# A change to a kernel

A Trainium2 kernel in raw Bass. Each change is traced through the code before it is run; then its result is given, and at the end why.

## The inputs

From the reference program:

~~~python
kernel_name = 'mk_xattn_seq_d1_seqx_r2_9a43aa'
~~~

The reference program's inputs, by name, type and shape:

~~~text
x: float32 [8, 512, 1024]
ctx_2048: float32 [8, 512, 1024]
mask_Bx1xSxS2_ff0: float32 [8, 1, 512, 512]
L0_xattn_Wq: float32 [1024, 1024]
L0_xattn_bq: float32 [1024]
L0_xattn_Wk: float32 [1024, 256]
L0_xattn_bk: float32 [256]
L0_xattn_Wv: float32 [1024, 256]
L0_xattn_bv: float32 [256]
L0_xattn_Wo: float32 [1024, 1024]
L0_xattn_bo: float32 [1024]
L0_xattn_gamma: float32 [1024]
L0_xattn_beta: float32 [1024]
~~~

## The kernel

This version passes the check below. Parts that the changes do not touch are left out, as marked.

~~~python
from contextlib import ExitStack
import concourse.bass as bass
from concourse import mybir
F32 = mybir.dt.float32
F32R = mybir.dt.float32r
ALU = mybir.AluOpType
ACT = mybir.ActivationFunctionType
P = 128
HIGHEST = 3.4028234e38
NG = 8
KD = 8
PV_PARTS = 1
BASE = {1: 256.32, 2: 463.56, 3: 671.62, 4: 879.00, 5: 1086.39, 6: 1293.78, 7: 1501.17}
PLACES = {
    "pro": {
        "x_load C": (0, 4),
        "x_turn C": (9.21, 9.85, 12.13, 13.42, 15.41, 16.34, 18.33, 20.91),
        "x_hi C": (9.97, 10.61, 12.89, 14.18, 16.17, 17.42, 19.09, 21.67),
        "x_lo C": (10.72, 12.01, 13.64, 14.93, 16.92, 19.5, 20.79, 22.42),
        "x_load X": (9.8, 15.6),
        "x_turn X": (22.64, 23.83, 25.27, 26.71, 29.87, 30.51, 32.18, 33.62),
        "x_hi X": (23.4, 24.65, 26.03, 27.47, 30.63, 31.88, 33.13, 34.38),
# ... lines 23 to 1011 left out
WINDOWS = {
# ... lines 1013 to 1019 left out
Y_TURN = {0: 2, 1: 2, 2: 3, 3: 3, 4: 3, 5: 4, 6: 4, 7: 5}
def kind_of(t, batches):
    return "pro" if t < 0 else "first" if t == 0 else "last" if t == batches - 1 else "mid"
def places_of(t, batches):
    return PLACES["second" if t == 1 else kind_of(t, batches)]
def tiles_in(t, batches):
    return [(x.rstrip("0123456789"), int(x[-1]), g) for g, xs in sorted(WINDOWS[kind_of(t, batches)].items())
            for x in xs.split()]
def depths(what, m):
    return {"h": range(4), "f": range(4, 6), "e": range(4, 8) if m < 4 else range(6, 8)}[what]
ROW_BLOCKS = ([("h", c, d) for c in range(2) for d in range(4)] + [("f", 1, 4), ("f", 1, 5)]
              + [("e", 0, 4), ("e", 0, 5), ("e", 0, 6), ("e", 1, 6), ("e", 0, 7), ("e", 1, 7)])
def steps(batches):
    entries = []
    for t in range(-1, batches):
        kind = kind_of(t, batches)
        at = places_of(t, batches)
        base = BASE[t] if kind in ("mid", "last") else 0.0
        def put(place, *entry):
            entries.append((base + place, len(entries), (t,) + entry))
        if t >= 0:
            for g in range(NG):
                put(at["stack"][g], "load_stack", g)
                for n in range(16):
                    for what in ("score", "max", "exp"):
                        put(at[what][g][n], what, g, n // 4, n % 4)
                for n in range(4):
                    put(at["turn"][g][n], "turn", g, n)
                    put(at["pv_out"][g][n], "pv_out", g, n)
                for n in range(PV_PARTS - 1):
                    put(at["pvp"][g][n], "pv", g, n)
                put(at["pv"][g], "pv", g, PV_PARTS - 1)
                for what in ("recip", "spread", "v_load", "sel", "rbc", "rbc_out", "norm"):
                    put(at[what][g], what, g)
                if kind != "last":
                    put(at["o_store"][g], "o_store", g)
            for st in range(4):
                put(at["mask"][st], "load_mask", st)
        for what in {"pro": "CX", "first": "CX", "mid": "OCX", "last": "OE"}[kind]:
# ... lines 1059 to 1068 left out
        for what, m, _ in tiles_in(t, batches):
# ... lines 1070 to 1091 left out
        for what in {"mid": "o", "last": "o"}.get(kind, ""):
# ... lines 1093 to 1113 left out
def attention_kernel(nc, x, ctx, mask, wq, bq, wk, bk, wv, bv, wo, bo, gamma, beta, out):
    B, L, D = x.shape
    S = ctx.shape[1]
    KV = wk.shape[1]
    HD = 32
    GH = D // KV
    LT = L // P
    NJ = S // 32
    SCALE = float(HD) ** -0.5
    EPS = 1e-6
    NB = B
    SLOTS = 11
    NW = 5
    assert (L, S, GH * HD, KV // HD, D // P) == (512, 512, P, NG, KD) and NB > 3
    STEPS = steps(NB)
    with ExitStack() as stack:
        def sb(name, shape, dt):
            return stack.enter_context(nc.sbuf_tensor(name, shape, dt))
        def sem(name):
            return stack.enter_context(nc.semaphore(name))
        def dram(name, shape, dt):
            return nc.dram_tensor(name, shape, dt, kind="Internal").ap()
# ... lines 1136 to 1140 left out
        o_d = dram("o_d", [NB * NG, P, L], F32)
        w_d = dram("w_d", [12, P, KD * P], F32)
        ident = sb("ident", [P, P], F32)
        pick = sb("pick", [P, HD], F32)
        bq_c = sb("bq_c", [P, NG], F32)
        bq_s = sb("bq_s", [P, NG], F32)
        bkv_c = sb("bkv_c", [P, 4], F32)
# ... lines 1148 to 1164 left out
        with nc.sbuf_tensor("w_raw", [P, NW, 2, KD // 2, P], F32) as w_raw:
# ... lines 1166 to 1170 left out
        x_t = sb("x_t", [P, 2, L], F32)
        part = sb("part", [P, 2, L], F32)
        part_hi = sb("part_hi", [P, 2, L], F32R)
        with nc.sbuf_tensor("first_c", [P, KD, 2, L], F32R) as first_c:
            pass
        turned_p = sb("turned_p", [P, NJ, GH, LT, 32], F32)
        probs = sb("probs", [P, 2, GH, S], F32)
        mask_l = sb("mask_l", [P, LT, S], F32)
        q_stack = [sb(f"q_stack{i}", [96, GH, L], F32R) for i in range(2)]
        k_stack = [sb(f"k_stack{i}", [96, S], F32R) for i in range(2)]
        v_all = sb("v_all", [P, 2, NJ * HD], F32)
        pv_sb = sb("pv_sb", [P, 4, L], F32)
        r_wide = sb("r_wide", [P, LT, GH, HD], F32)
        r_all = sb("r_all", [P, L], F32)
        o_sb = sb("o_sb", [P, L], F32)
        yT_sb = sb("yT_sb", [P, 2, L], F32)
        y_sb = sb("y_sb", [P, LT, D], F32)
        bank = [stack.enter_context(nc.psum_tensor(f"bank{i}", [P, 512], F32)) for i in range(8)]
        S_ps = bank[0:4]
        PV_ps = bank[4:8]
        C = bank[4:6]
        R_ps, Y_ps, O_ps = bank[6], bank[6], bank[7]
        consts_ready = sem("consts_ready")
        biases_in, bias_scaled = sem("biases_in"), sem("bias_scaled")
        relay_in = sem("relay_in")
# ... lines 1196 to 1200 left out
        x_turned, hi_done, lo_done = sem("x_turned"), sem("hi_done"), sem("lo_done")
        c_half = [sem("c_half0"), sem("c_half1")]
        c_full = [sem("c_full0"), sem("c_full1")]
        c_free = [sem("c_free0"), sem("c_free1")]
        part_hi_done, part_lo_done = sem("part_hi_done"), sem("part_lo_done")
        part_stored = [sem("part_stored0"), sem("part_stored1")]
        v_turned, v_in = sem("v_turned"), [sem("v_in0"), sem("v_in1")]
        mask_in = [sem(f"mask_in{i}") for i in range(4)]
        stack_in = [sem("stack_in0"), sem("stack_in1")]
        score_done, max_done, exp_done, turned = sem("score_done"), sem("max_done"), sem("exp_done"), sem("turned")
        pv_done, pv_out = sem("pv_done"), sem("pv_out")
        recip_done, spread_done = sem("recip_done"), sem("spread_done")
        rbc_done, rbc_out = sem("rbc_done"), sem("rbc_out")
        sel_done, normed, out_stored = sem("sel_done"), sem("normed"), sem("out_stored")
        rows_in, res_in = sem("rows_in"), sem("res_in")
        y_turned, y_added = sem("y_turned"), sem("y_added")
        y_stat, y_mv, y_std, y_rstd, y_mean = (sem(n) for n in ("y_stat", "y_mv", "y_std", "y_rstd", "y_mean"))
        w_used, bo_in, row_res = sem("w_used"), sem("bo_in"), sem("row_res")
        row_full, row_kept, row_biased, row_added = (sem(n) for n in ("row_full", "row_kept", "row_biased", "row_added"))
        end_added = sem("end_added")
        pv_out_v = sem("pv_out_v")
        row_mean_done, row_sq_done, row_std_done = sem("row_mean_done"), sem("row_sq_done"), sem("row_std_done")
        row_rstd_done, row_scaled = sem("row_rstd_done"), sem("row_scaled")
        z_cen, z_mul, z_done, z_stored = sem("z_cen"), sem("z_mul"), sem("z_done"), sem("z_stored")
        def wait(eng, s, n):
            if n > 0:
                eng.wait_ge(s, n)
        def direct(t, what):
            return t <= 0 or t == 1 and what == "q"
        TILE, HALF, WEIGHT, W_IN, PART, STORED, PASSED, NEW_IN_BANK = {}, {}, {}, {}, {}, {}, {}, set()
# ... lines 1231 to 1263 left out
        ROWS = [(e[2], e[3]) for e in STEPS if e[1] == "row" and e[4] == depths(e[2], e[3])[-1]]
        ROW = {x: n + 1 for n, x in enumerate(ROWS)}
        FULL = [x for x in ROWS if x[1] % 4 < 3]
        USES = [(e[2], e[3] // 4, e[4]) for e in STEPS if e[1] == "row" and e[3] % 4 == 3]
        KEPT = ROWS[:12]
# ... lines 1269 to 1271 left out
        WINDOW = {new[:3]: new[3] for new in NEW_IN_BANK}
        FIRST_TILES = [max(n for x, n in TILE.items() if x[0] == -1 and x[2] % 2 == c) for c in range(2)]
        BIASES_AT = [n for n, e in enumerate(STEPS) if e[1] == "w_load"][3] + 1
        CHUNKS = [(t, what, d) for t in range(-1, NB)
                  for what in {"pro": "CX", "first": "CX", "mid": "OCX", "last": "OE"}[kind_of(t, NB)]
                  for d in range(KD)]
        CHUNK = {x: n + 1 for n, x in enumerate(CHUNKS)}
        RING = CHUNKS[KD:]
        PLACE = {x: n for n, x in enumerate(RING)}
        THROUGH = [x for x in CHUNKS if x[1] != "E"]
        TURN = {x: n for n, x in enumerate(THROUGH)}
        def chunk_at(t, what, d):
            if (t, what) == (-1, "C"):
                return [first_c[:, d, i, :] for i in range(2)]
            n = PLACE[t, what, d] % SLOTS
            return [ring_hi[:, n, :], ring_lo[:, n, :]]
        def used_up(eng, t, what, d):
            n = PLACE.get((t, what, d), -1) - SLOTS
            if n >= 0:
                u, old, i = RING[n]
                last = {"C": (u, "kv", 3), "X": (u + 1, "q", 7), "O": (u, "o", 7)}[old]
                half_used(eng, last + (i // 4,))
        def tiles_until(t, g, c):
            return max(PASSED.get((u, w, c), 0) for u in range(t + 1) for w in range(NG) if (u, w) <= (t, g)) or FIRST_TILES[c]
        def half_used(eng, x):
            if x[1] == "b":
                eng.wait_ge(w_used, x[2] + 1)
                return
            eng.wait_ge((c_half, c_full)[x[3]][x[2] % 2], HALF[x])
        def x_no(t, what, d):
            return 16 * (t + 1) + {"C": 0, "X": 8}[what] + d + 1
        def v_no(t, m):
            return 2 * (t + 1) + m - 1
        def group(t, g):
            return NG * t + g
        def number(t, g, st, h):
            return 16 * group(t, g) + 4 * st + h
        def row_batch(t, what):
            return t if what == "e" else t - 1
        def source(t, what):
            return {"kv": (t, "C"), "Q": (t, "X"), "q": (t - 1, "X"), "o": (t, "O")}[what]
        def weight_id(what, m):
            return {"kv": 0, "q": 4, "Q": 4}[what] + m
        def queries_of(t, g):
            return (t, "q", g) if g >= 4 or t == 0 and g >= 1 else (t - 1, "Q", g)
        def y_before(t, g):
            return 0 if t == 0 else NG * (t - 1) + sum(1 for w in Y_TURN.values() if w <= g)
        def first_raw(what, half):
            return {("C", 0): probs[:, 0, :, :].rearrange("p h s -> p (h s)"),
                    ("C", 1): probs[:, 1, :, :].rearrange("p h s -> p (h s)"),
                    ("X", 0): pv_sb[:, :, :].rearrange("p r l -> p (r l)"),
                    ("X", 1): x_raw[:, :, :, :].rearrange("p b l f -> p (b l f)")}[what, half]\
                .rearrange("p (l f) -> p l f", f=128)
        def row_bank(what, m):
            return bank[m] if what == "e" else C[m % 2]
        LAST_ROWS = [x_raw[:, 0, :, :].rearrange("p l f -> p (l f)"), x_raw[:, 1, :, :].rearrange("p l f -> p (l f)"),
                     part[:, :, :].rearrange("p c l -> p (c l)"),
                     part_hi[:, :, :].bitcast(F32).rearrange("p c l -> p (c l)")]
        def row_made(eng, what, m):
            if m % 4 == 3:
                eng.wait_ge(w_used, USES.index((what, m // 4, depths(what, m)[-1])) + 1)
            else:
                eng.wait_ge(row_full, FULL.index((what, m)) + 1)
        def sums_bank(t, g):
            return S_ps[3] if (t, g) == (NB - 1, NG - 1) else R_ps
        block = stack.enter_context(nc.Block())
        @block.sync
        def _(sp):
            def load_x(t, what, p):
# ... lines 1341 to 1347 left out
                n = 8 * t + (4 if what == "X" else 0) + p
                sp.wait_ge(x_turned, 16 + max(0, 2 * (n - 1)))
                for r in range(4):
                    sp.dma_start(x_raw[32 * r:32 * (r + 1), p % 2, :, :],
                                 rows[:, :, 256 * r + 64 * p:256 * r + 64 * (p + 1)]).then_inc(x_in[p % 2], 16)
            def load_o(t, what, d):
                b = row_batch(t, what)
                n = TURN[t, what, d]
                sp.wait_ge(out_stored, 16 * (NG * b + d + 1))
                sp.wait_ge(lo_done, CHUNK[THROUGH[n - 2]])
                sp.dma_start(x_t[:, n % 2, :], o_d[NG * b + d]).then_inc(o_in[d % 2], 16)
            def load_mask(t, st):
                wait(sp, max_done, number(t - 1, NG - 1, st, 3) + 1)
                sp.dma_start(mask_l[:, st, :], mask[t, 0].rearrange("(a p) s -> p a s", p=P)[:, st, :])\
                  .then_inc(mask_in[st], 16)
            def rows_of(i):
                w, m = (wk, i) if i < 2 else (wv, i - 2) if i < 4 else (wq, i - 4)
                return [a[:, :, m * P:(m + 1) * P] for a in w.rearrange("(r k p) c -> r p k c", r=4, p=32)]
            def relay(i):
                to = w_d[i].rearrange("p (k c) -> p k c", k=KD)
                for r, rows in enumerate(rows_of(i)):
                    sp.dma_start(to[32 * r:32 * (r + 1), :, :], rows).then_inc(relay_in, 16)
# ... lines 1370 to 1393 left out
            def store_qk(t, what, m):
                sp.wait_ge(part_lo_done, PART[t, what, m])
                if what == "kv":
                    hi_dst, lo_dst, row = k_hi_d, k_lo_d, 2 * (t + 1) + m
                else:
                    hi_dst, lo_dst, row = q_hi_d, q_lo_d, NG * (t if what == "q" else t + 1) + m
                sp.dma_start(hi_dst[row], part_hi[:, m % 2, :].bitcast(F32)).then_inc(part_stored[m % 2], 16)
                sp.dma_start(lo_dst[row], part[:, m % 2, :]).then_inc(part_stored[m % 2], 16)
            def store_v(t, m):
                sp.wait_ge(v_turned, v_no(t, m))
                sp.dma_start(v_d[2 * (t + 1) + m - 2], part_hi[:, m % 2, :].bitcast(F32))\
                  .then_inc(part_stored[m % 2], 16)
            def load_stack(t, g):
                G = group(t, g)
# ... lines 1408 to 1418 left out
            def load_v(t, g):
                wait(sp, pv_done, group(t, g) - 1)
                sp.wait_ge(part_stored[g // 4], STORED[t - 1, "kv", 2 + g // 4][0])
                for r in range(4):
                    sp.dma_start(v_all[32 * r:32 * (r + 1), g % 2, :],
                                 v_d[2 * t + g // 4][HD * (g % 4):HD * (g % 4 + 1), :]).then_inc(v_in[g % 2], 16)
            for n, (t, *e) in enumerate(STEPS):
# ... lines 1426 to 1454 left out
                elif kind == "o_store":
                    G = group(t, e[1])
                    sp.wait_ge(normed, G + 1)
                    sp.dma_start(o_d[G], o_sb[:, :]).then_inc(out_stored, 16)
                elif kind == "res_load":
                    what, lt = e[1:]
                    b = row_batch(t, what)
                    wait(sp, z_stored, 64 * b)
                    sp.dma_start(y_sb[:, lt, :], x[b, lt * P:(lt + 1) * P, :]).then_inc(res_in, 16)
                elif kind == "row_res":
                    lt = e[1]
                    if lt < 2:
                        sp.wait_ge(x_turned, 16 * NB)
                    else:
                        for c in range(2):
# ... lines 1470 to 1475 left out
                elif kind == "z_store":
                    b, lt = row_batch(t, e[1]), e[2]
                    sp.wait_ge(z_done, LT * b + lt + 1)
                    sp.dma_start(out[b, lt * P:(lt + 1) * P, :], y_sb[:, lt, :]).then_inc(z_stored, 16)
            sp.wait_ge(z_stored, 64 * NB)
        @block.gpsimd
        def _(pool):
            nc.gpsimd.memset(ident[:, :], 0.0).then_inc(consts_ready, 1)
            nc.gpsimd.memset(pick[:, :], 0.0).then_inc(consts_ready, 1)
            nc.gpsimd.memset(eps_c[:, :], EPS).then_inc(consts_ready, 1)
            pool.wait_ge(consts_ready, 3)
            nc.gpsimd.affine_select(out=ident[:, :], in_=ident[:, :], compare_op=ALU.not_equal, fill=1.0, base=0,
                                    pattern=[[-1, P]], channel_multiplier=1).then_inc(consts_ready, 1)
            for c in range(4):
                pool.wait_ge(consts_ready, 4 + c)
                nc.gpsimd.affine_select(out=pick[:, :], in_=pick[:, :], compare_op=ALU.not_equal, fill=1.0,
                                        base=-32 * c, pattern=[[-1, HD]], channel_multiplier=1)\
                  .then_inc(consts_ready, 1)
            for t, *e in STEPS:
                kind = e[0]
                if kind == "w_lo":
                    n = WEIGHT[t, e[1], e[2], e[3]]
                    pool.wait_ge(w_hi_done, n + 1)
                    nc.gpsimd.tensor_tensor(w_sb[:, n % NW, 1, :, :], w_raw[:, n % NW, 1, :, :],
                                            w_sb[:, n % NW, 0, :, :].bitcast(F32), ALU.subtract).then_inc(w_lo_done, 1)
                elif kind == "lo":
                    what, m = e[1:]
                    c = m % 2
                    pool.wait_ge(part_hi_done, PART[t, what, m])
                    nc.gpsimd.tensor_tensor(part[:, c, :], part[:, c, :], part_hi[:, c, :].bitcast(F32), ALU.subtract)\
                      .then_inc(part_lo_done, 1)
                elif kind == "x_lo" and not (t == -1 and e[1] == "X") and e[1:] != ["E", 7]:
                    x = (t, e[1], e[2])
                    hi, lo = chunk_at(*x)
                    pool.wait_ge(hi_done, CHUNK[x])
                    nc.gpsimd.tensor_tensor(lo, o_sb[:, :] if e[1] == "E" else x_t[:, TURN[x] % 2, :], hi.bitcast(F32),
                                            ALU.subtract).then_inc(lo_done, 1)
                elif kind == "spread":
                    G = group(t, e[1])
                    pool.wait_ge(recip_done, G + 1)
                    wait(pool, rbc_done, G)
                    nc.gpsimd.tensor_copy(r_wide[:, :, :, :].rearrange("p a h d -> p (a h) d"),
                                          r_sums[:, :].rearrange("p (a o) -> p a o", o=1).broadcast_to([P, 16, HD]))\
# ... lines 1519 to 1545 left out
        def _(act):
            for t, *e in STEPS:
# ... lines 1548 to 1554 left out
                elif kind == "x_hi":
                    what, d = e[1:]
                    x = (t, what, d)
                    if what in "CX":
                        act.wait_ge(x_turned, x_no(*x))
                    elif what == "O":
                        act.wait_ge(o_in[d % 2], 16 * (4 * row_batch(t, what) + d // 2 + 1))
                    else:
                        act.wait_ge(normed, group(t, d) + 1)
                    used_up(act, *x)
                    nc.scalar.activation(chunk_at(*x)[0], o_sb[:, :] if what == "E" else x_t[:, TURN[x] % 2, :],
                                         ACT.Copy).then_inc(hi_done, 1)
                elif kind == "keep":
                    what, m = e[1:]
                    c = m % 2
                    if (t, what, m) == (-1, "kv", 0):
                        act.wait_ge(biases_in, 64)
                        nc.scalar.mul(bq_s[:, :], bq_c[:, :], SCALE).then_inc(bias_scaled, 1)
                        act.wait_ge(bias_scaled, 1)
# ... lines 1574 to 1588 left out
                elif kind == "exp":
                    g, st, h = e[1:]
                    n = number(t, g, st, h)
                    i = 4 * st + h
                    act.wait_ge(max_done, n + 1)
                    nc.scalar.activation(probs[:, st % 2, h, :], probs[:, st % 2, h, :], ACT.Exp, scale=-1.0,
                                         bias=shift[:, g % 2, i:i + 1], accum_out=sums[:, g % 2, i:i + 1])\
                      .then_inc(exp_done, 1)
                elif kind == "pv_out" and not (group(t, e[1]) == NG * NB - 1 and e[2] >= 2):
                    g, r = e[1:]
                    G = group(t, g)
                    if r == 0:
                        act.wait_ge(pv_done, G + 1)
                        if G:
                            act.wait_ge(sel_done, G)
                        else:
                            act.wait_ge(x_turned, 12)
                    nc.scalar.activation(pv_sb[:, r, :], PV_ps[r][:, :], ACT.Copy).then_inc(pv_out, 1)
                elif kind == "rbc_out":
                    G = group(t, e[1])
                    act.wait_ge(rbc_done, G + 1)
                    wait(act, normed, G)
                    nc.scalar.activation(r_all[:, :], sums_bank(t, e[1])[:, :], ACT.Copy).then_inc(rbc_out, 1)
                elif kind == "root":
                    act.wait_ge(y_mv, LT * (row_batch(t, e[1]) + 1))
                    nc.scalar.activation(std[:, :], mean_var[:, :, 1], ACT.Sqrt, bias=eps_c[:, :]).then_inc(y_std, 1)
                elif kind == "z":
                    what, lt = e[1:]
                    act.wait_ge(y_mean, row_batch(t, what) + 1)
                    nc.scalar.activation(y_sb[:, lt, :], y_sb[:, lt, :], ACT.Identity, scale=rstd[:, lt:lt + 1],
                                         bias=minus_mean[:, lt:lt + 1]).then_inc(z_cen, 1)
# ... lines 1620 to 1639 left out
        def _(dve):
            for t, *e in STEPS:
                kind = e[0]
                if kind == "x_turn":
# ... lines 1644 to 1654 left out
                    if n >= 2:
                        dve.wait_ge(lo_done, CHUNK[THROUGH[n - 2]])
                    nc.vector.transpose(x_t[:, n % 2, :].rearrange("p (l c) -> p l c", c=32), rows)\
                      .then_inc(x_turned, 1)
                elif kind == "pv_out" and group(t, e[1]) == NG * NB - 1 and e[2] >= 2:
                    r = e[2]
                    if r == 2:
                        dve.wait_ge(pv_done, NG * NB)
                        dve.wait_ge(sel_done, NG * NB - 1)
                    nc.vector.tensor_copy(pv_sb[:, r, :], PV_ps[r][:, :]).then_inc(pv_out_v, 1)
                elif kind == "x_lo" and (t == -1 and e[1] == "X" or e[1:] == ["E", 7]):
                    x = (t, e[1], e[2])
                    hi, lo = chunk_at(*x)
                    dve.wait_ge(hi_done, CHUNK[x])
                    nc.vector.tensor_tensor(lo, o_sb[:, :] if e[1] == "E" else x_t[:, TURN[x] % 2, :], hi.bitcast(F32),
                                            ALU.subtract).then_inc(lo_done, 1)
                elif kind == "v_turn":
                    m = e[1]
                    dve.wait_ge(c_free[m % 2], TILE[t, "kv", m])
                    nc.vector.transpose(part_hi[:, m % 2, :].bitcast(F32), part[:, m % 2, :]).then_inc(v_turned, 1)
                elif kind == "max":
                    g, st, h = e[1:]
# ... lines 1677 to 1688 left out
                elif kind == "turn":
                    g, st = e[1:]
                    G = group(t, g)
# ... lines 1692 to 1700 left out
                elif kind == "recip":
                    g = e[1]
                    G = group(t, g)
                    dve.wait_ge(exp_done, 16 * (G + 1))
                    wait(dve, spread_done, G)
                    nc.vector.reciprocal(r_sums[:, :], sums[:, g % 2, :]).then_inc(recip_done, 1)
                elif kind == "norm":
                    g = e[1]
                    G = group(t, g)
                    dve.wait_ge(sel_done, G + 1)
                    dve.wait_ge(rbc_out, G + 1)
                    if t == NB - 1 and g > 0:
                        dve.wait_ge(lo_done, CHUNK[t, "E", g - 1])
                    else:
                        wait(dve, out_stored, 16 * G)
                    nc.vector.tensor_tensor(o_sb[:, :], O_ps[:, :], r_all[:, :], ALU.mult).then_inc(normed, 1)
                elif kind == "row_add" and e[1] == "e":
                    what, m = e[1:]
                    lt, c = m % 4, m // 4
# ... lines 1720 to 1765 left out
                elif kind == "rstd":
                    b = row_batch(t, e[1])
                    dve.wait_ge(y_std, b + 1)
                    nc.vector.reciprocal(rstd[:, :], std[:, :]).then_inc(y_rstd, 1)
                    dve.wait_ge(y_rstd, b + 1)
                    nc.vector.scalar_tensor_tensor(out=minus_mean[:, :], in0=mean_var[:, :, 0], scalar=-1.0,
                                                   in1=rstd[:, :], op0=ALU.mult, op1=ALU.mult).then_inc(y_mean, 1)
        @block.tensor
        def _(pe):
            pe.wait_ge(consts_ready, 8)
            def project(t, what, m, a, b):
                c = m % 2
                x = (t, what, m)
                half = a // 12
                if a == 0:
                    wait(pe, c_free[c], TILE[x] - 1)
                    if x in WINDOW and group(t, WINDOW[x]) > 0:
                        pe.wait_ge(pv_out, 4 * (group(t, WINDOW[x]) - 1) + c + 1)
                if a % 12 == 0:
                    pe.wait_ge(w_lo_done, WEIGHT[x + (half,)] + 1)
                n_w = WEIGHT[x + (half,)] % NW
                for n in range(a, b):
                    d, third = n // 3, n % 3
                    src = source(t, what) + (d,)
                    if third == 0 and m == 0:
                        pe.wait_ge(lo_done, CHUNK[src])
                    hi, lo = chunk_at(*src)
                    mm = nc.tensor.matmul(C[c][:, :], w_sb[:, n_w, (1, 0, 0)[third], d % 4, :], (hi, lo, hi)[third],
                                          start=(n == 0), stop=(n == 23))
                if b % 12 == 0:
                    mm.then_inc((c_half, c_full)[half][c], 1)
            def project_rows(t, what, m, d):
                lt, c = m % 4, m // 4
                steps_ = depths(what, m)
                n = WEIGHT[t, "b", ROW_BLOCKS.index((what, c, d)), 0]
                if d == steps_[0]:
                    if what == "e":
                        if m < 3:
                            pe.wait_ge(max_done, number(t, NG - 1, 3, m) + 1)
                        elif m == 3:
                            pe.wait_ge(rbc_out, NG * NB)
                        elif m < 6:
                            pe.wait_ge(pv_out, 4 * (NG * NB - 1) + m - 3)
                        elif m == 6:
                            pe.wait_ge(pv_out_v, 1)
                        else:
                            pe.wait_ge(normed, NG * NB)
                    else:
                        at = ROW[what, m] - 2
                        if at > 0:
                            pe.wait_ge(row_kept, at)
                        else:
                            pe.wait_ge(c_free[m % 2], TILE[t, "o", 6 + m])
                        if m in (0, 1) or m == 4 or m == 5:
                            g = 7 if what == "f" else 5 + c
                            pe.wait_ge(pv_out, 4 * (group(t, g) - 1) + m % 2 + 1)
                pe.wait_ge(lo_done, CHUNK[t, "E", d])
                pe.wait_ge(w_lo_done, n + 1)
                hi, lo = (a[:, P * lt:P * (lt + 1)] for a in chunk_at(t, "E", d))
# ... lines 1825 to 1829 left out
            for t, *e in STEPS:
# ... lines 1831 to 1840 left out
                elif kind == "score":
# ... lines 1842 to 1844 left out
                    if st == 0 and h == 0:
                        pe.wait_ge(stack_in[b], 96 * (4 * t + g // 2 + 1))
                    wait(pe, max_done, n - 3)
                    nc.tensor.matmul(S_ps[h][:, :], q_stack[b][:, h, st * P:(st + 1) * P], k_stack[b][:, :],
                                     start=True, stop=True).then_inc(score_done, 1)
                elif kind == "pv":
                    g, n = e[1:]
                    G = group(t, g)
                    if n == 0:
                        pe.wait_ge(turned, 4 * (G + 1))
                        pe.wait_ge(v_in[g % 2], 64 * (4 * t + g // 2 + 1))
                        for c in range(2):
                            pe.wait_ge(c_free[c], tiles_until(t, g, c))
                        if t == NB - 1 and g >= 5:
                            pe.wait_ge(row_kept, 4 * (g - 4))
                        wait(pe, normed, G)
                        if g in Y_TURN.values():
                            wait(pe, y_added, y_before(t, g))
                    for jj in range(4 * n // PV_PARTS, 4 * (n + 1) // PV_PARTS):
                        for c in range(4):
                            for r in range(4):
                                j = 4 * jj + c
                                mm = nc.tensor.matmul(PV_ps[r][32 * c:32 * (c + 1), :],
                                                      v_all[32 * r:32 * (r + 1), g % 2, HD * j:HD * (j + 1)],
                                                      turned_p[32 * r:32 * (r + 1), j, :, :, :]
                                                      .rearrange("p h a c -> p (h a c)"),
                                                      start=(jj == 0), stop=(jj == 3))
                    if n == PV_PARTS - 1:
                        mm.then_inc(pv_done, 1)
                elif kind == "sel":
                    G = group(t, e[1])
                    if G < NG * NB - 1:
                        pe.wait_ge(pv_out, 4 * (G + 1))
                    else:
                        pe.wait_ge(pv_out, 4 * G + 2)
                        pe.wait_ge(pv_out_v, 2)
                    for h in range(GH):
                        mm = nc.tensor.matmul(O_ps[HD * h:HD * (h + 1), :]
                                              .rearrange("p (a r c) -> p r a c", a=LT, r=4), pick[:, :],
                                              pv_sb[:, :, P * h:P * (h + 1)].rearrange("p r (a c) -> p r a c", c=32),
                                              start=True, stop=True)
                    mm.then_inc(sel_done, 1)
                elif kind == "rbc":
                    G = group(t, e[1])
                    pe.wait_ge(spread_done, G + 1)
                    to = sums_bank(t, e[1])
                    if to is not R_ps:
                        pe.wait_ge(max_done, 16 * NG * NB)
                    for a in range(LT):
                        mm = nc.tensor.transpose(to[:, a * P:(a + 1) * P],
                                                 r_wide[:, a, :, :].rearrange("p h d -> p (h d)"), ident[:, :])
                    mm.then_inc(rbc_done, 1)
                elif kind == "y_turn":
                    what, m = e[1:]
                    n = KD * row_batch(t, what) + m
                    pe.wait_ge(c_free[m % 2], TILE[t, what, m])
                    pe.wait_ge(rbc_out, group(t, Y_TURN[m]))
                    if m > 0:
                        pe.wait_ge(y_added, n)
                    for a in range(LT):
                        mm = nc.tensor.transpose(Y_ps[:, a * P:(a + 1) * P], yT_sb[:, m % 2, a * P:(a + 1) * P],
                                                 ident[:, :])
                    mm.then_inc(y_turned, 1)
_INS = ["x", "ctx_2048", "mask_Bx1xSxS2_ff0", "L0_xattn_Wq", "L0_xattn_bq", "L0_xattn_Wk", "L0_xattn_bk",
        "L0_xattn_Wv", "L0_xattn_bv", "L0_xattn_Wo", "L0_xattn_bo", "L0_xattn_gamma", "L0_xattn_beta"]
def kernel(**inputs):
# ... lines 1911 to 1916 left out
    for name in _INS:
        a = _np.ascontiguousarray(inputs[name])
        arrays[f"in_{name}_dram"] = a
        args.append(nc.dram_tensor(f"in_{name}_dram", a.shape, _mybir.dt.from_np(a.dtype), kind="ExternalInput").ap())
    shape = inputs["x"].shape
    args.append(nc.dram_tensor("out_0_dram", shape, _mybir.dt.float32, kind="ExternalOutput").ap())
# ... lines 1923 to 1926 left out
~~~

## The check

Each version is built for the chip and then run in the instruction-level simulator with its race detector on. The run must end, and the outputs must be finite and agree with the reference within bounds. A version can fail by a data race, a semaphore race, a deadlock, NaN or inf, wrong values, a read of memory that it has not written, or a refusal by the build. The simulator fills memory that was never written with NaN and refuses most reads of bytes that still belong to an earlier tile.

## Change 1, to the kernel above

~~~diff
--- before.py
+++ after.py
@@ -1,3 +1,4 @@
+import itertools
 from contextlib import ExitStack
 import concourse.bass as bass
 from concourse import mybir
@@ -9,7 +10,7 @@
 HIGHEST = 3.4028234e38
 NG = 8
 KD = 8
-PV_PARTS = 1
+NORM_BEHIND = 4.2
 BASE = {1: 256.32, 2: 463.56, 3: 671.62, 4: 879.00, 5: 1086.39, 6: 1293.78, 7: 1501.17}
 PLACES = {
     "pro": {
@@ -1043,14 +1044,15 @@
                 for n in range(16):
                     for what in ("score", "max", "exp"):
                         put(at[what][g][n], what, g, n // 4, n % 4)
+                put(at["turn"][g][3] - 0.02, "recip", g)
+                put(at["turn"][g][3] - 0.01, "spread", g)
                 for n in range(4):
                     put(at["turn"][g][n], "turn", g, n)
-                    put(at["pv_out"][g][n], "pv_out", g, n)
-                for n in range(PV_PARTS - 1):
-                    put(at["pvp"][g][n], "pv", g, n)
-                put(at["pv"][g], "pv", g, PV_PARTS - 1)
-                for what in ("recip", "spread", "v_load", "sel", "rbc", "rbc_out", "norm"):
-                    put(at[what][g], what, g)
+                put(at["pv"][g] - 0.02, "rbc", g)
+                put(at["pv"][g] - 0.01, "rbc_out", g)
+                put(at["pv"][g], "pv", g)
+                put(at["pv"][g] + NORM_BEHIND, "norm", g)
+                put(at["v_load"][g], "v_load", g)
                 if kind != "last":
                     put(at["o_store"][g], "o_store", g)
             for st in range(4):
@@ -1141,7 +1143,6 @@
         o_d = dram("o_d", [NB * NG, P, L], F32)
         w_d = dram("w_d", [12, P, KD * P], F32)
         ident = sb("ident", [P, P], F32)
-        pick = sb("pick", [P, HD], F32)
         bq_c = sb("bq_c", [P, NG], F32)
         bq_s = sb("bq_s", [P, NG], F32)
         bkv_c = sb("bkv_c", [P, 4], F32)
@@ -1179,17 +1180,16 @@
         q_stack = [sb(f"q_stack{i}", [96, GH, L], F32R) for i in range(2)]
         k_stack = [sb(f"k_stack{i}", [96, S], F32R) for i in range(2)]
         v_all = sb("v_all", [P, 2, NJ * HD], F32)
-        pv_sb = sb("pv_sb", [P, 4, L], F32)
         r_wide = sb("r_wide", [P, LT, GH, HD], F32)
         r_all = sb("r_all", [P, L], F32)
-        o_sb = sb("o_sb", [P, L], F32)
+        o_sb = sb("o_sb", [P, 2, L], F32)
         yT_sb = sb("yT_sb", [P, 2, L], F32)
         y_sb = sb("y_sb", [P, LT, D], F32)
-        bank = [stack.enter_context(nc.psum_tensor(f"bank{i}", [P, 512], F32)) for i in range(8)]
-        S_ps = bank[0:4]
-        PV_ps = bank[4:8]
+        S_ps = [stack.enter_context(nc.psum_tensor(f"bank{i}", [P, 512], F32)) for i in range(4)]
+        O_ps = stack.enter_context(nc.psum_tensor("o_bank", [P, 4, 512], F32))
+        bank = S_ps + [O_ps[:, i, :] for i in range(4)]
         C = bank[4:6]
-        R_ps, Y_ps, O_ps = bank[6], bank[6], bank[7]
+        Y_ps, R_ps = bank[6], bank[7]
         consts_ready = sem("consts_ready")
         biases_in, bias_scaled = sem("biases_in"), sem("bias_scaled")
         relay_in = sem("relay_in")
@@ -1208,17 +1208,16 @@
         mask_in = [sem(f"mask_in{i}") for i in range(4)]
         stack_in = [sem("stack_in0"), sem("stack_in1")]
         score_done, max_done, exp_done, turned = sem("score_done"), sem("max_done"), sem("exp_done"), sem("turned")
-        pv_done, pv_out = sem("pv_done"), sem("pv_out")
+        pv_done = sem("pv_done")
         recip_done, spread_done = sem("recip_done"), sem("spread_done")
         rbc_done, rbc_out = sem("rbc_done"), sem("rbc_out")
-        sel_done, normed, out_stored = sem("sel_done"), sem("normed"), sem("out_stored")
+        normed, out_stored = sem("normed"), [sem("out_stored0"), sem("out_stored1")]
         rows_in, res_in = sem("rows_in"), sem("res_in")
         y_turned, y_added = sem("y_turned"), sem("y_added")
         y_stat, y_mv, y_std, y_rstd, y_mean = (sem(n) for n in ("y_stat", "y_mv", "y_std", "y_rstd", "y_mean"))
         w_used, bo_in, row_res = sem("w_used"), sem("bo_in"), sem("row_res")
         row_full, row_kept, row_biased, row_added = (sem(n) for n in ("row_full", "row_kept", "row_biased", "row_added"))
         end_added = sem("end_added")
-        pv_out_v = sem("pv_out_v")
         row_mean_done, row_sq_done, row_std_done = sem("row_mean_done"), sem("row_sq_done"), sem("row_std_done")
         row_rstd_done, row_scaled = sem("row_rstd_done"), sem("row_scaled")
         z_cen, z_mul, z_done, z_stored = sem("z_cen"), sem("z_mul"), sem("z_done"), sem("z_stored")
@@ -1319,7 +1318,7 @@
         def first_raw(what, half):
             return {("C", 0): probs[:, 0, :, :].rearrange("p h s -> p (h s)"),
                     ("C", 1): probs[:, 1, :, :].rearrange("p h s -> p (h s)"),
-                    ("X", 0): pv_sb[:, :, :].rearrange("p r l -> p (r l)"),
+                    ("X", 0): y_sb[:, 0:2, :].rearrange("p r l -> p (r l)"),
                     ("X", 1): x_raw[:, :, :, :].rearrange("p b l f -> p (b l f)")}[what, half]\
                 .rearrange("p (l f) -> p l f", f=128)
         def row_bank(what, m):
@@ -1332,8 +1331,6 @@
                 eng.wait_ge(w_used, USES.index((what, m // 4, depths(what, m)[-1])) + 1)
             else:
                 eng.wait_ge(row_full, FULL.index((what, m)) + 1)
-        def sums_bank(t, g):
-            return S_ps[3] if (t, g) == (NB - 1, NG - 1) else R_ps
         block = stack.enter_context(nc.Block())
         @block.sync
         def _(sp):
@@ -1353,7 +1350,7 @@
             def load_o(t, what, d):
                 b = row_batch(t, what)
                 n = TURN[t, what, d]
-                sp.wait_ge(out_stored, 16 * (NG * b + d + 1))
+                sp.wait_ge(out_stored[d % 2], 16 * ((NG * b + d) // 2 + 1))
                 sp.wait_ge(lo_done, CHUNK[THROUGH[n - 2]])
                 sp.dma_start(x_t[:, n % 2, :], o_d[NG * b + d]).then_inc(o_in[d % 2], 16)
             def load_mask(t, st):
@@ -1455,10 +1452,12 @@
                 elif kind == "o_store":
                     G = group(t, e[1])
                     sp.wait_ge(normed, G + 1)
-                    sp.dma_start(o_d[G], o_sb[:, :]).then_inc(out_stored, 16)
+                    sp.dma_start(o_d[G], o_sb[:, G % 2, :]).then_inc(out_stored[G % 2], 16)
                 elif kind == "res_load":
                     what, lt = e[1:]
                     b = row_batch(t, what)
+                    if b == 0:
+                        sp.wait_ge(x_turned, 12)
                     wait(sp, z_stored, 64 * b)
                     sp.dma_start(y_sb[:, lt, :], x[b, lt * P:(lt + 1) * P, :]).then_inc(res_in, 16)
                 elif kind == "row_res":
@@ -1481,16 +1480,10 @@
         @block.gpsimd
         def _(pool):
             nc.gpsimd.memset(ident[:, :], 0.0).then_inc(consts_ready, 1)
-            nc.gpsimd.memset(pick[:, :], 0.0).then_inc(consts_ready, 1)
             nc.gpsimd.memset(eps_c[:, :], EPS).then_inc(consts_ready, 1)
-            pool.wait_ge(consts_ready, 3)
+            pool.wait_ge(consts_ready, 2)
             nc.gpsimd.affine_select(out=ident[:, :], in_=ident[:, :], compare_op=ALU.not_equal, fill=1.0, base=0,
                                     pattern=[[-1, P]], channel_multiplier=1).then_inc(consts_ready, 1)
-            for c in range(4):
-                pool.wait_ge(consts_ready, 4 + c)
-                nc.gpsimd.affine_select(out=pick[:, :], in_=pick[:, :], compare_op=ALU.not_equal, fill=1.0,
-                                        base=-32 * c, pattern=[[-1, HD]], channel_multiplier=1)\
-                  .then_inc(consts_ready, 1)
             for t, *e in STEPS:
                 kind = e[0]
                 if kind == "w_lo":
@@ -1508,7 +1501,7 @@
                     x = (t, e[1], e[2])
                     hi, lo = chunk_at(*x)
                     pool.wait_ge(hi_done, CHUNK[x])
-                    nc.gpsimd.tensor_tensor(lo, o_sb[:, :] if e[1] == "E" else x_t[:, TURN[x] % 2, :], hi.bitcast(F32),
+                    nc.gpsimd.tensor_tensor(lo, o_sb[:, e[2] % 2, :] if e[1] == "E" else x_t[:, TURN[x] % 2, :], hi.bitcast(F32),
                                             ALU.subtract).then_inc(lo_done, 1)
                 elif kind == "spread":
                     G = group(t, e[1])
@@ -1562,7 +1555,7 @@
                     else:
                         act.wait_ge(normed, group(t, d) + 1)
                     used_up(act, *x)
-                    nc.scalar.activation(chunk_at(*x)[0], o_sb[:, :] if what == "E" else x_t[:, TURN[x] % 2, :],
+                    nc.scalar.activation(chunk_at(*x)[0], o_sb[:, d % 2, :] if what == "E" else x_t[:, TURN[x] % 2, :],
                                          ACT.Copy).then_inc(hi_done, 1)
                 elif kind == "keep":
                     what, m = e[1:]
@@ -1594,21 +1587,11 @@
                     nc.scalar.activation(probs[:, st % 2, h, :], probs[:, st % 2, h, :], ACT.Exp, scale=-1.0,
                                          bias=shift[:, g % 2, i:i + 1], accum_out=sums[:, g % 2, i:i + 1])\
                       .then_inc(exp_done, 1)
-                elif kind == "pv_out" and not (group(t, e[1]) == NG * NB - 1 and e[2] >= 2):
-                    g, r = e[1:]
-                    G = group(t, g)
-                    if r == 0:
-                        act.wait_ge(pv_done, G + 1)
-                        if G:
-                            act.wait_ge(sel_done, G)
-                        else:
-                            act.wait_ge(x_turned, 12)
-                    nc.scalar.activation(pv_sb[:, r, :], PV_ps[r][:, :], ACT.Copy).then_inc(pv_out, 1)
                 elif kind == "rbc_out":
                     G = group(t, e[1])
                     act.wait_ge(rbc_done, G + 1)
                     wait(act, normed, G)
-                    nc.scalar.activation(r_all[:, :], sums_bank(t, e[1])[:, :], ACT.Copy).then_inc(rbc_out, 1)
+                    nc.scalar.activation(r_all[:, :], R_ps[:, :], ACT.Copy).then_inc(rbc_out, 1)
                 elif kind == "root":
                     act.wait_ge(y_mv, LT * (row_batch(t, e[1]) + 1))
                     nc.scalar.activation(std[:, :], mean_var[:, :, 1], ACT.Sqrt, bias=eps_c[:, :]).then_inc(y_std, 1)
@@ -1656,17 +1639,11 @@
                         dve.wait_ge(lo_done, CHUNK[THROUGH[n - 2]])
                     nc.vector.transpose(x_t[:, n % 2, :].rearrange("p (l c) -> p l c", c=32), rows)\
                       .then_inc(x_turned, 1)
-                elif kind == "pv_out" and group(t, e[1]) == NG * NB - 1 and e[2] >= 2:
-                    r = e[2]
-                    if r == 2:
-                        dve.wait_ge(pv_done, NG * NB)
-                        dve.wait_ge(sel_done, NG * NB - 1)
-                    nc.vector.tensor_copy(pv_sb[:, r, :], PV_ps[r][:, :]).then_inc(pv_out_v, 1)
                 elif kind == "x_lo" and (t == -1 and e[1] == "X" or e[1:] == ["E", 7]):
                     x = (t, e[1], e[2])
                     hi, lo = chunk_at(*x)
                     dve.wait_ge(hi_done, CHUNK[x])
-                    nc.vector.tensor_tensor(lo, o_sb[:, :] if e[1] == "E" else x_t[:, TURN[x] % 2, :], hi.bitcast(F32),
+                    nc.vector.tensor_tensor(lo, o_sb[:, e[2] % 2, :] if e[1] == "E" else x_t[:, TURN[x] % 2, :], hi.bitcast(F32),
                                             ALU.subtract).then_inc(lo_done, 1)
                 elif kind == "v_turn":
                     m = e[1]
@@ -1707,13 +1684,16 @@
                 elif kind == "norm":
                     g = e[1]
                     G = group(t, g)
-                    dve.wait_ge(sel_done, G + 1)
+                    dve.wait_ge(pv_done, G + 1)
                     dve.wait_ge(rbc_out, G + 1)
-                    if t == NB - 1 and g > 0:
-                        dve.wait_ge(lo_done, CHUNK[t, "E", g - 1])
+                    if t == NB - 1 and g > 1:
+                        dve.wait_ge(lo_done, CHUNK[t, "E", g - 2])
                     else:
-                        wait(dve, out_stored, 16 * G)
-                    nc.vector.tensor_tensor(o_sb[:, :], O_ps[:, :], r_all[:, :], ALU.mult).then_inc(normed, 1)
+                        wait(dve, out_stored[G % 2], 16 * (G // 2))
+                    rows = "p (a r c) -> p r a c"
+                    nc.vector.tensor_tensor(o_sb[:, G % 2, :].rearrange(rows, a=LT, r=4),
+                                            O_ps[:, :, 0:P].rearrange("p r (a c) -> p r a c", a=LT),
+                                            r_all[:, :].rearrange(rows, a=LT, r=4), ALU.mult).then_inc(normed, 1)
                 elif kind == "row_add" and e[1] == "e":
                     what, m = e[1:]
                     lt, c = m % 4, m // 4
@@ -1772,7 +1752,7 @@
                                                    in1=rstd[:, :], op0=ALU.mult, op1=ALU.mult).then_inc(y_mean, 1)
         @block.tensor
         def _(pe):
-            pe.wait_ge(consts_ready, 8)
+            pe.wait_ge(consts_ready, 3)
             def project(t, what, m, a, b):
                 c = m % 2
                 x = (t, what, m)
@@ -1780,7 +1760,7 @@
                 if a == 0:
                     wait(pe, c_free[c], TILE[x] - 1)
                     if x in WINDOW and group(t, WINDOW[x]) > 0:
-                        pe.wait_ge(pv_out, 4 * (group(t, WINDOW[x]) - 1) + c + 1)
+                        pe.wait_ge(normed, group(t, WINDOW[x]))
                 if a % 12 == 0:
                     pe.wait_ge(w_lo_done, WEIGHT[x + (half,)] + 1)
                 n_w = WEIGHT[x + (half,)] % NW
@@ -1800,14 +1780,8 @@
                 n = WEIGHT[t, "b", ROW_BLOCKS.index((what, c, d)), 0]
                 if d == steps_[0]:
                     if what == "e":
-                        if m < 3:
+                        if m < 4:
                             pe.wait_ge(max_done, number(t, NG - 1, 3, m) + 1)
-                        elif m == 3:
-                            pe.wait_ge(rbc_out, NG * NB)
-                        elif m < 6:
-                            pe.wait_ge(pv_out, 4 * (NG * NB - 1) + m - 3)
-                        elif m == 6:
-                            pe.wait_ge(pv_out_v, 1)
                         else:
                             pe.wait_ge(normed, NG * NB)
                     else:
@@ -1818,7 +1792,7 @@
                             pe.wait_ge(c_free[m % 2], TILE[t, "o", 6 + m])
                         if m in (0, 1) or m == 4 or m == 5:
                             g = 7 if what == "f" else 5 + c
-                            pe.wait_ge(pv_out, 4 * (group(t, g) - 1) + m % 2 + 1)
+                            pe.wait_ge(normed, group(t, g))
                 pe.wait_ge(lo_done, CHUNK[t, "E", d])
                 pe.wait_ge(w_lo_done, n + 1)
                 hi, lo = (a[:, P * lt:P * (lt + 1)] for a in chunk_at(t, "E", d))
@@ -1848,57 +1822,38 @@
                     nc.tensor.matmul(S_ps[h][:, :], q_stack[b][:, h, st * P:(st + 1) * P], k_stack[b][:, :],
                                      start=True, stop=True).then_inc(score_done, 1)
                 elif kind == "pv":
-                    g, n = e[1:]
+                    g = e[1]
                     G = group(t, g)
-                    if n == 0:
-                        pe.wait_ge(turned, 4 * (G + 1))
-                        pe.wait_ge(v_in[g % 2], 64 * (4 * t + g // 2 + 1))
-                        for c in range(2):
-                            pe.wait_ge(c_free[c], tiles_until(t, g, c))
-                        if t == NB - 1 and g >= 5:
-                            pe.wait_ge(row_kept, 4 * (g - 4))
-                        wait(pe, normed, G)
-                        if g in Y_TURN.values():
-                            wait(pe, y_added, y_before(t, g))
-                    for jj in range(4 * n // PV_PARTS, 4 * (n + 1) // PV_PARTS):
-                        for c in range(4):
-                            for r in range(4):
-                                j = 4 * jj + c
-                                mm = nc.tensor.matmul(PV_ps[r][32 * c:32 * (c + 1), :],
-                                                      v_all[32 * r:32 * (r + 1), g % 2, HD * j:HD * (j + 1)],
-                                                      turned_p[32 * r:32 * (r + 1), j, :, :, :]
-                                                      .rearrange("p h a c -> p (h a c)"),
-                                                      start=(jj == 0), stop=(jj == 3))
-                    if n == PV_PARTS - 1:
-                        mm.then_inc(pv_done, 1)
-                elif kind == "sel":
-                    G = group(t, e[1])
-                    if G < NG * NB - 1:
-                        pe.wait_ge(pv_out, 4 * (G + 1))
-                    else:
-                        pe.wait_ge(pv_out, 4 * G + 2)
-                        pe.wait_ge(pv_out_v, 2)
-                    for h in range(GH):
-                        mm = nc.tensor.matmul(O_ps[HD * h:HD * (h + 1), :]
-                                              .rearrange("p (a r c) -> p r a c", a=LT, r=4), pick[:, :],
-                                              pv_sb[:, :, P * h:P * (h + 1)].rearrange("p r (a c) -> p r a c", c=32),
-                                              start=True, stop=True)
-                    mm.then_inc(sel_done, 1)
+                    pe.wait_ge(turned, 4 * (G + 1))
+                    pe.wait_ge(v_in[g % 2], 64 * (4 * t + g // 2 + 1))
+                    for c in range(2):
+                        pe.wait_ge(c_free[c], tiles_until(t, g, c))
+                    if t == NB - 1 and g >= 5:
+                        pe.wait_ge(row_kept, 4 * (g - 4))
+                    if g in Y_TURN.values():
+                        wait(pe, y_added, y_before(t, g))
+                    pe.wait_ge(rbc_out, G + 1)
+                    wait(pe, normed, G)
+                    for j in range(NJ):
+                        for h, r in itertools.product(range(GH), range(4)):
+                            mm = nc.tensor.matmul(O_ps[32 * h:32 * (h + 1), r, 0:P],
+                                                  v_all[32 * r:32 * (r + 1), g % 2, HD * j:HD * (j + 1)],
+                                                  turned_p[32 * r:32 * (r + 1), j, h, :, :].rearrange("p a c -> p (a c)"),
+                                                  start=(j == 0), stop=(j == NJ - 1))
+                    mm.then_inc(pv_done, 1)
                 elif kind == "rbc":
                     G = group(t, e[1])
                     pe.wait_ge(spread_done, G + 1)
-                    to = sums_bank(t, e[1])
-                    if to is not R_ps:
-                        pe.wait_ge(max_done, 16 * NG * NB)
+                    wait(pe, normed, G)
                     for a in range(LT):
-                        mm = nc.tensor.transpose(to[:, a * P:(a + 1) * P],
+                        mm = nc.tensor.transpose(R_ps[:, a * P:(a + 1) * P],
                                                  r_wide[:, a, :, :].rearrange("p h d -> p (h d)"), ident[:, :])
                     mm.then_inc(rbc_done, 1)
                 elif kind == "y_turn":
                     what, m = e[1:]
                     n = KD * row_batch(t, what) + m
                     pe.wait_ge(c_free[m % 2], TILE[t, what, m])
-                    pe.wait_ge(rbc_out, group(t, Y_TURN[m]))
+                    pe.wait_ge(normed, group(t, Y_TURN[m]))
                     if m > 0:
                         pe.wait_ge(y_added, n)
                     for a in range(LT):
~~~

### Trace

1. Hunks in order.
- `itertools` is imported and `NORM_BEHIND = 4.2` replaces `PV_PARTS`.
- `steps`: recip and spread move just before turn 3; rbc and rbc_out move just before pv; norm goes to pv + 4.2; sel and pv_out vanish.
- `pick` and `pv_sb` go; `o_sb` gains a second slot; PSUM banks 4-7 become one `o_bank`; `R_ps` moves from bank 6 to bank 7; `Y_ps` stays in bank 6.
- Semaphores `pv_out`, `sel_done` and `pv_out_v` go; `out_stored` becomes two.
- `first_raw("X", 0)` moves to `y_sb[:, 0:2, :]`; `res_load` gains a wait; `sums_bank` goes.
- Constants: `consts_ready` counts to 3.
- The E readers use `o_sb[:, d % 2, :]`; norm reads four banks; the waits of project, rows h and f and y_turn become `normed`, rbc gains one, and pv gains `rbc_out`.

2. Do the new pv matmuls compute the old sum? `O_ps[32h:32h+32, r, 0:128]` takes v rows 32r..32r+31 and `turned_p[32r.., j, h, a, c]`, summed over j = 0..15. The old code ran jj 0..3 with c 0..3, j = 4jj+c, and then added the four c blocks with `pick`. The same 16 terms now add in PSUM. The column is (a c) inside bank r, so the query is 128a+32r+c. Norm writes `o_sb` in "p (a r c)" order, which is that query. `r_all` is the transpose of `r_wide[p, a, h, d]`: row (h d), column 128a+p, p = 32r+c. All three views have shape [128, 4, 4, 32], and the values agree.

3. Does `start=(j == 0)` clear another group's bits? The 16 open groups per j are (h, r): quadrant h of bank r, each pair once. The Trainium skill's PSUM page puts the zero region at bank × written quadrants, so no group clears another. It also warns that different row tiles must not share a bank. The row tile is r and the bank is r, so row tiles never meet; column tiles h share a bank on disjoint quadrants, which is allowed.

4. Operand legality. Norm has one PSUM input spanning four banks, one SBUF input, three free dims and fp32 output. VectorE is allowed one PSUM tensor, and one instruction may read several banks. `bank[4:8]` are now [128, 512] views, and every printed use slices two dims. SBUF shrinks: 8 KiB of `pv_sb` and 128 bytes of `pick` go, 2 KiB of `o_sb` is added.

5. Bank 7 now holds both sums and pv for r = 3. Group G: `rbc` waits `spread_done` G+1 and `normed` G, so norm G-1 has read bank 7. ACT copies after `rbc_done` G+1. Then pv has `pe.wait_ge(rbc_out, G + 1)` before overwriting. Norm waits `pv_done` G+1 and `rbc_out` G+1. At G = 0 the zero waits are skipped with no prior reader. `r_all` is rewritten only after `normed` G. The chain closes for G = 0, 17 and the last.

6. Banks 4, 5 and 6. A project tile in window g waits `normed` group(t, g): norm g-1 has finished reading all four banks, stronger than the old one-bank `pv_out`. pv still waits `c_free`. y_turn waits `normed` up to the group before Y_TURN[m], and pv waits `y_added`. Rows h and f wait `normed` group(t, 5/6/7), and pv 5..7 wait `row_kept` 4, 8, 12. Rows e: m = 3 now waits `max_done` 16·NG·NB, enough since S_ps[3] no longer holds sums; m ≥ 4 wait for all norms. No reader is left uncovered.

7. `sums`, `r_sums`, `r_wide`. Recip G waits `exp_done` 16(G+1) and `spread_done` G; spread G waits `recip_done` G+1 and `rbc_done` G. exp of group G+2 rewrites `sums[g % 2]` after a max that DVE issues after recip G. Where recip moves earlier, it shortens the life of `sums`.

8. `o_sb` slots and stores. Store G increments `out_stored[G % 2]`; norm G waits 16·(G//2). G = 0, 1: no wait. G = 2: 16 on slot 0, store 0. G = 17: 128 on slot 1, the eight odd stores 1..15. Only one store per semaphore is in flight. `load_o` for chunk d of batch b waits 16·((8b+d)//2+1), exactly that store. In the last batch g = 0, 1 wait for the older stores, and g ≥ 2 wait for `lo` of E g-2, which follows its `hi`. Slot reuse is safe.

9. `lo_done` has two incrementers at the end: Pool for E6, DVE for E7. Formerly norm 7 waited E6's `lo`; now it waits E5's. Can E7's increment stand in for E6's in the PE wait on `CHUNK[t, "E", 6]`? E7 needs norm 7, which needs `rbc_out` 8NB, rbc, and spread of group 7 on Pool. If `x_lo` E6 precedes that spread in Pool's queue, its increment comes first, provided Pool increments complete in that order, as the count waits on `lo_done` already require. E6's place is left out; it follows norm 6 at pv[6] + 4.2, while spread 7 stands at turn 3 of group 7, later. The order is probable but unproved by printed lines.

10. `y_sb` as raw x: 2·1024 floats equals the old 4·512. Its first overwriter is `res_load` of b = 0, with `sp.wait_ge(x_turned, 12)`: eight C turns and the four X turns of half 0. That is the wait formerly held by pv_out.

11. Constants: two memsets, wait 2, one affine_select, total 3; PE waits 3. No printed line still waits for 8 or uses a removed semaphore.

12. Deadlock. Every wait should point backward in place. rbc (pv-0.02), rbc_out (pv-0.01), pv, norm (pv+4.2) do, if turn 3 precedes pv, as the `turned` wait requires. PE items that now wait norm G-1 are project tiles, y_turn and rows. y_turn formerly waited rbc_out, after the longer sel chain, so it probably lies past 4.2. A project tile formerly waited `pv_out` here; one placed before 4.2 could hang, for instance if a later score fed a max ahead of norm on DVE. The places are left out, so this stays a residual risk.

13. Weighing. No certain fault was found. The risks are the dropped E6 wait of step 9 and the unseen places of step 12. The riskiest new access is pv writing bank 7 over the sums, closed by `pe.wait_ge(rbc_out, G + 1)`. The forecast is a pass, with a semaphore race or deadlock as the alternatives.

Verdict before the run: it passes the check (chance of passing: 68 in 100).

### Result

The version passed the check.

## Why change 1 passed

A near version failed with a semaphore race:

~~~text
SemaphoreRace: DVE (I-9203) waits for semaphore $151 out_stored >= 112, which can be met by SP (I-612) (incremented it to 112) and also by SP (I-652) (incremented it to 128): on hardware the wait may pass after either.
~~~

From that version to this one:

~~~diff
--- before.py
+++ after.py
@@ -1212,5 +1212,5 @@
         recip_done, spread_done = sem("recip_done"), sem("spread_done")
         rbc_done, rbc_out = sem("rbc_done"), sem("rbc_out")
-        normed, out_stored = sem("normed"), sem("out_stored")
+        normed, out_stored = sem("normed"), [sem("out_stored0"), sem("out_stored1")]
         rows_in, res_in = sem("rows_in"), sem("res_in")
         y_turned, y_added = sem("y_turned"), sem("y_added")
@@ -1351,5 +1351,5 @@
                 b = row_batch(t, what)
                 n = TURN[t, what, d]
-                sp.wait_ge(out_stored, 16 * (NG * b + d + 1))
+                sp.wait_ge(out_stored[d % 2], 16 * ((NG * b + d) // 2 + 1))
                 sp.wait_ge(lo_done, CHUNK[THROUGH[n - 2]])
                 sp.dma_start(x_t[:, n % 2, :], o_d[NG * b + d]).then_inc(o_in[d % 2], 16)
@@ -1453,5 +1453,5 @@
                     G = group(t, e[1])
                     sp.wait_ge(normed, G + 1)
-                    sp.dma_start(o_d[G], o_sb[:, G % 2, :]).then_inc(out_stored, 16)
+                    sp.dma_start(o_d[G], o_sb[:, G % 2, :]).then_inc(out_stored[G % 2], 16)
                 elif kind == "res_load":
                     what, lt = e[1:]
@@ -1690,5 +1690,5 @@
                         dve.wait_ge(lo_done, CHUNK[t, "E", g - 2])
                     else:
-                        wait(dve, out_stored, 16 * (G - 1))
+                        wait(dve, out_stored[G % 2], 16 * (G // 2))
                     rows = "p (a r c) -> p r a c"
                     nc.vector.tensor_tensor(o_sb[:, G % 2, :].rearrange(rows, a=LT, r=4),
~~~

The place most easily broken is the second `o_sb` slot, because two stores may now be in flight.

In the near version norm G waited `16 * (G - 1)` on one `out_stored`. The named 112 is G = 8, which needs stores 0 to 6. Norm 7 had waited only 96, so store 7 could be issued while store 6 was unfinished. I-612 and I-652 are likely stores 6 and 7. Either could raise the count to 112, so norm 8 might overwrite slot 0 while store 6 still read it.

The deciding rule comes from the message: a wait must not be meetable by an increment that it did not count, unless that increment is ordered after the wait or after the increments that the wait counted. The Trainium skill's DMA page gives the chip side: early engine completions of one DMA can fill another's count, so each in-flight slot needs its own semaphore.

Here `.then_inc(out_stored[G % 2], 16)` and `wait(dve, out_stored[G % 2], 16 * (G // 2))` hold it. Norm 8 waits 64 on slot 0: stores 0, 2, 4, 6. Store 8 needs norm 8, so no later store on that semaphore can be in flight. `load_o` counts by the same parity. The original kernel was protected by `16 * G`, which finished every store before the next norm.

The trace in hindsight. The forecast was right. Step 8 decided it: "Only one store per semaphore is in flight". It stated this without deriving it; norm G+2's wait for store G supplies the proof. Its counts recount correctly: G = 17 gives 16·8 = 128, from odd stores 1 to 15.

Step 12's list of PE items that now wait for norm G-1 is incomplete: `rbc` also gained `wait(pe, normed, G)`, as step 5 says. This is harmless, since `rbc` stands just before pv, which already waited for the same count. Step 12's "after the longer sel chain" was a guess: the old `rbc_out` waits name `rbc_done` and `normed`, and the places are left out. Step 9 also rested on left-out places.

The pass settles, for the simulator, that E6 and E7 raise no reported race on `lo_done` and that the new `normed` waits do not deadlock. It does not settle the chip; that is not run.

To carry over. When a buffer gains a second slot and its wait is relaxed by one DMA, check whether two DMAs can now be in flight on one semaphore; give each slot its own and recount every waiter by parity.
